# A change to a kernel

A Trainium2 kernel in raw Bass for eight cores. Each change is traced through the code before it is run; then its result is given, and at the end why.

## The inputs

From the reference program:

~~~python
kernel_name = 'mk_recurrent_d1_jaxref_r8_4ffe1e'
~~~

The reference program's inputs, by name, type and shape, before any split over the cores:

~~~text
L0_attn_hidden_states: float32 [1, 1024, 512]
L0_attn_q_a_w: float32 [512, 192]
L0_attn_q_a_norm_w: float32 [192]
L0_attn_q_b_w: float32 [192, 6144]
L0_attn_kv_a_w: float32 [512, 128]
L0_attn_kv_a_norm_w: float32 [64]
L0_attn_kv_b_w: float32 [64, 8192]
L0_attn_o_w: float32 [4096, 512]
L0_attn_idx_wq_w: float32 [512, 2048]
L0_attn_idx_wk_w: float32 [512, 128]
L0_attn_idx_weights_w: float32 [512, 16]
L0_ffn_W_base: float32 [512, 512]
L0_ffn_b_base: float32 [512]
L0_ffn_W_router: float32 [8, 512]
L0_ffn_lora_A: float32 [8, 16, 512]
L0_ffn_lora_B: float32 [8, 512, 16]
~~~

## The kernel

This version passes the check below. Parts that the changes do not touch are left out, as marked.

~~~python
from contextlib import ExitStack
import concourse.bass as bass
from concourse import mybir
F32 = mybir.dt.float32
F32R = mybir.dt.float32r
F16 = mybir.dt.float16
BF16 = mybir.dt.bfloat16
I32 = mybir.dt.int32
U32 = mybir.dt.uint32
ALU = mybir.AluOpType
ACT = mybir.ActivationFunctionType
AX = mybir.AxisListType.X
NCORES = 8
P = 128
S, HID = 1024, 512
NT = S // P
HC = HID // P
H, NOPE, ROPE, VD = 32, 128, 64, 128
QR, KVR = 192, 64
Q2 = QR - P
IH, ID, TOPK = 16, 128, 128
E, R = 8, 16
EPS = 1e-5
ROWS = S // NCORES
NQ, RB = 8, ROWS // 8
ORDER = [0, 7, 1, 6, 2, 5, 3, 4]
HALF = ROWS // 2
NHP = IH // 2
NGRP, GH = 4, 8
NB, BH = 4, 8
BP = BH // 2
TILES = NGRP * NQ
CIW, CRT, CLO = QR, QR + IH, QR + IH + E
NOWN = CLO + E * R
SCALE = float(NOPE + ROPE) ** -0.5
IW_SCALE = float(IH) ** -0.5 * float(ID) ** -0.5
LORA_SCALE = 2.0
FUTURE = -3.0e38
TAKEN = -3.4e38
BAR = -3.2e38
MASKED = -1.0e30
ROUNDS = TOPK // 8
SWAP = [i ^ 1 for i in range(32)]
NBUF = 4
SRING = 6
def extent(b):
    return P * (b + 1)
def block_of(i):
    return ORDER[i % NQ]
def mask_at(b):
    return sum(extent(k) for k in range(b))
def chunks_of(b):
    n = b + 1
    return [(0, n)] if n <= 4 else [(0, (n + 1) // 2), ((n + 1) // 2, n // 2)]
CHUNKS = [(i, b0, nb) for i in range(TILES) for b0, nb in chunks_of(block_of(i))]
FIRST_CHUNK = [min(n for n, c in enumerate(CHUNKS) if c[0] == i) for i in range(TILES)]
LAST_CHUNK = [max(n for n, c in enumerate(CHUNKS) if c[0] == i) for i in range(TILES)]
MASK_PIECES = [(b, lo, min(lo + 512, extent(b))) for b in ORDER for lo in range(0, extent(b), 512)]
MASK_DONE = {b: max(m for m, piece in enumerate(MASK_PIECES) if piece[0] == b) + 1 for b in ORDER}
LATE_BATCHES = (2, 3)
NPAIR = H // 2
ROPE_AFTER = 10
EARLY_PAIRS = 14
# ... lines 64 to 67 left out
        for at, what in ((0, "pe"), (2, "c"), (3, "ph")):
# ... lines 69 to 73 left out
        for at, w in zip((0, 1, 3, 5, 7), work):
            fill_at.setdefault(NQ * (g + 1) + 1 + at, []).append(w)
    def scores(i):
        masks = [("m", m) for m, piece in enumerate(MASK_PIECES) if piece[0] == ORDER[i]] if i < NQ else []
        return [("s", i)] + masks
# ... lines 79 to 89 left out
    for at in sorted(fill_at):
        plan += fill_at[at]
    return plan
PLAN = attention_plan()
RING = ("m", "t", "ot", "vo")
RING_USES = [w for w in PLAN if w[0] in RING]
def build(nc, A):
    with ExitStack() as ctx:
        def sb(name, shape, dt=F32):
            return ctx.enter_context(nc.sbuf_tensor(name, shape, dt))
        def sem(name):
            return ctx.enter_context(nc.semaphore(name))
        ps = ctx.enter_context(nc.psum_tensor("ps", [P, 8, 512], F32))
# ... lines 103 to 110 left out
        ireg = sb("ireg", [P, HC * IH * ID])
        hreg = sb("hreg", [P, 2, BH * 256])
        pairw = sb("pairw", [P, 2, 2, BP * P])
        Wc = sb("Wc", [P, 2, 2, BP * P])
        Kh = [sb(f"K{k}h", [P, S], F32R) for k in "TF"]
        Kl = [sb(f"K{k}l", [P, S], F32R) for k in "TF"]
        Vhl = sb("Vhl", [P, NT, 2, KVR], F16)
        Qh = sb("Qh", [P, H * P], F32R)
        Ql = sb("Ql", [P, H * P], F32R)
        qT = sb("qT", [P, 2, P])
        acc = sb("acc", [P, S])
        Sm = sb("Sm", [P, 2, S])
# ... lines 123 to 125 left out
        pj = sb("pj", [P, NOWN])
        qn = sb("qn", [P, QR])
        hwsb = sb("hwsb", [P, E * R])
        hwT = sb("hwT", [P, P])
        ropeC = sb("ropeC", [P, P])
        ropeS = sb("ropeS", [P, P])
        OT = pairw[:, 0, :, :]
# ... lines 133 to 135 left out
        small = sb("small", [P, 304])
        den = sb("den", [P, TILES])
        rden = sb("rden", [P, TILES])
        nmax = sb("nmax", [P, TILES])
        top8 = sb("top8", [P, 8])
        xin = xreg[:, :].rearrange("p (t d) -> p t d", t=NT)
        WbT = xreg[:, 0:HC * HID].rearrange("p (c n) -> p c n", c=HC)
        at = HC * HID
        loraB = xreg[:, at:at + HID]; at += HID
        pjk = xreg[:, at:at + NT * P].rearrange("p (t n) -> p t n", t=NT); at += NT * P
        ktab = xreg[:, at:at + NT * ROPE].rearrange("p (t a n) -> p t a n", t=NT, a=2); at += NT * ROPE
        assert at <= NT * HID
        mrep = xreg[:, 0:mask_at(NQ) // 2].bitcast(BF16)
        assert mask_at(NQ) // 2 <= HC * HID + HID
        xnT = treg[:, :].rearrange("p (c s) -> p c s", c=HC)
        Kf = treg[:, 0:4 * 512].rearrange("p (a n) -> p a n", a=4)
        Pr = [treg[:, S:S + 512], treg[:, 0:S]]
        PTh = treg[:, 2 * S:2 * S + NBUF * 256].bitcast(F16).rearrange("p (a n) -> p a n", a=NBUF)
        PTl = treg[:, 3 * S:3 * S + NBUF * 256].bitcast(F16).rearrange("p (a n) -> p a n", a=NBUF)
        iqw = ireg[:, :].rearrange("p (j c n) -> p j c n", j=4, c=HC)
        Wvo = ireg[:, :].rearrange("p (k n) -> p k n", k=NPAIR)
        VOW = 2 * (HID + KVR)
        vow = [ireg[:, HC * IH * ID - (5 - k) * VOW:HC * IH * ID - (4 - k) * VOW] for k in range(5)]
        vow += [hreg[:, :, :].rearrange("p a n -> p (a n)")[:, k * VOW:(k + 1) * VOW] for k in range(3)]
        vow += [xreg[:, HC * HID + HID:HC * HID + HID + VOW]]
        headw = [hreg[:, k, :].rearrange("p (h n) -> p h n", h=BH) for k in range(2)]
        iqh, iql = Qh[:, 0:IH * P], Ql[:, 0:IH * P]
        ikh, ikl = Kh[0], Kl[0]
        upper = (cf, m1, m2)
        kcross = m1[:, :].rearrange("p (t n) -> p t n", t=NT)
        kbuf = Sm[:, :, :].rearrange("p a n -> p (a n)")[:, 0:NT * 192].rearrange("p (t n) -> p t n", t=NT)
        ktmp = Sm[:, :, :].rearrange("p a n -> p (a n)")[:, NT * 192:NT * 256].rearrange("p (t n) -> p t n", t=NT)
        keypos = Sm[:, 0, :]
        acc2 = [Sm[:, 1, HALF * 8:2 * HALF * 8], Sm[:, 0, :]]
        Sm2 = [Sm[:, 1, 0:512], Sm[:, 0, :]]
        xnown = Sm[:, 1, 0:HID]
        cmask = sb("cmask", [P, P], BF16)
        On = sb("On", [P, NQ, KVR])
        wqb = sb("wqb", [P, QR])
        bias = wearly[:, 0:HID]
        zbuf = wearly[:, HID:2 * HID]
        ebuf = wearly[:, 2 * HID:3 * HID]
        gate = zbuf
        yout = ebuf
        Qv = [q[:, :].rearrange("p (g b h r) -> p g b h r", g=NGRP, b=NQ, h=GH) for q in (Qh, Ql)]
        (s_xo, s_wown, s_ikw, s_kvw, s_const, s_wkcol, s_bias, s_wb) = map(
            sem, "s_xo s_wown s_ikw s_kvw s_const s_wkcol s_bias s_wb".split())
        s_x = [sem(f"s_x{k}") for k in range(4)]
        s_iqw = [sem(f"s_iqw{k}") for k in range(4)]
        s_pairw = [sem(f"s_pairw{k}") for k in range(2)]
        s_headw = [sem(f"s_headw{k}") for k in range(2)]
        s_vow = [sem(f"s_vow{k}") for k in range(len(vow))]
        s_out = sem("s_out")
        (s_init, s_ident, s_keypos, s_bn, s_mv, s_var, s_sd, s_rs, s_xn, s_xna, s_xt, s_xc, s_pj, s_pjc, s_vec, s_pool,
         s_ik, s_ikh, s_ikl, s_iq, s_iqh, s_iql, s_sc, s_relu, s_acc, s_upper, s_index) = map(sem, (
             "s_init s_ident s_keypos s_bn s_mv s_var s_sd s_rs s_xn s_xna s_xt s_xc s_pj s_pjc s_vec s_pool "
             "s_ik s_ikh s_ikl s_iq s_iqh s_iql s_sc s_relu s_acc s_upper s_index").split())
        (s_sq, s_ms, s_rt, s_qn, s_hw, s_logit, s_ex, s_qt, s_qtc, s_ckv, s_ckvc, s_ksq, s_kms, s_krt, s_krec, s_rk, s_lat, s_lat2, s_krope,
         s_vh, s_v, s_kt, s_kth, s_ktf, s_ktl, s_wc, s_wcc, s_c, s_cf, s_ch, s_cl, s_pe, s_rot, s_rope, s_ph, s_pl,
         s_ffn, s_zc, s_z, s_e, s_e1, s_re, s_top, s_mask, s_mrep, s_mrepc) = map(sem, (
             "s_sq s_ms s_rt s_qn s_hw s_logit s_ex s_qt s_qtc s_ckv s_ckvc s_ksq s_kms s_krt s_krec s_rk s_lat s_lat2 s_krope "
             "s_vh s_v s_kt s_kth s_ktf s_ktl s_wc s_wcc s_c s_cf s_ch s_cl s_pe s_rot s_rope s_ph s_pl "
             "s_ffn s_zc s_z s_e s_e1 s_re s_top s_mask s_mrep s_mrepc").split())
        (s_s, s_masked, s_exp, s_pt, s_hi, s_lo, s_av, s_rden, s_on, s_ott, s_ot, s_vo, s_voc, s_f, s_last, s_y) = map(sem, (
            "s_s s_masked s_exp s_pt s_hi s_lo s_av s_rden s_on s_ott s_ot s_vo s_voc s_f s_last s_y").split())
        block = ctx.enter_context(nc.Block())
        WCB = [(2, 3), (4, 5)]
        CB, PB = (6, 6, 7, 7), (7, 1, 7, 7)
        VOB = [7] + [(7, 0, 1)[p % 3] for p in range(NPAIR - 1)]
        FFNB = 0
        KTB = (2, 3, 4, 5)
        SBANK = [slice(2, 3), slice(0, 2)]
        TBANK, OBANK, FBANK, LASTBANK = (4, 5, 6), 3, 7, (0, 1)
        def places(b, part):
            hs = slice((b % 2) * BP, (b % 2) * BP + BP)
            even = slice(0, 64) if part == 0 else slice(64, P)
            odd = slice(64, P) if part == 0 else slice(0, 64)
            return (even, 2 * (b // 2), hs), (odd, 2 * (b // 2) + 1, hs)
        VOW_AT = (0, 1, 2, 3, 4, 8, 5, 6, 7, 2, 3, 4, 5, 6, 7, 8)
        VOW_LOADS = [VOW_AT[:p].count(at) + 1 for p, at in enumerate(VOW_AT)]
        VOW_FREE = [max((k for k in range(p) if VOW_AT[k] == at), default=None) for p, at in enumerate(VOW_AT)]
        IQB = (5, 6, 0, 1)
        LN_GROUPS = ((0, 1), (1, 5), (5, 9))
        LN_ACT = (3, 4, 7, 8)
        UNITS = [(hp, half, lo) for hp in range(NHP) for half, lo in ((0, 0), (1, 0), (1, 512))]
        @block.sync
        def _(sp):
            sp.dma_start(xown[:, :], A["xown"]).then_inc(s_xo, 16)
            sp.dma_start(wown, A["wown"]).then_inc(s_wown, 16)
            xv = A["x"].rearrange("(t p) d -> p t d", p=P)
            def key_rows(k):
                sp.dma_start(xin[:, 2 * k:2 * k + 2, :], xv[:, 2 * k:2 * k + 2, :]).then_inc(s_x[k], 16)
            def index_weights(j):
                sp.dma_start(iqw[:, j], A["iqw"][j]).then_inc(s_iqw[j], 16)
            key_rows(0)
            key_rows(1)
            index_weights(0)
            key_rows(2)
            sp.dma_start(ikw, A["ikw"]).then_inc(s_ikw, 16)
            key_rows(3)
            for dst, src in ((wqb[:, :], A["wq_norm"].partition_broadcast(P)), (ropeC[:, :], A["ropeC"]), (ropeS[:, :], A["ropeS"]),
                             (rowpos[:, :], A["rowpos"])):
                sp.dma_start(dst, src).then_inc(s_const, 16)
            for j in range(1, 4):
                index_weights(j)
            sp.dma_start(kvw, A["kvw"]).then_inc(s_kvw, 16)
            sp.wait_ge(s_init, 2)
            for half in range(2):
                for col in (half, 2):
                    sp.dma_start(wkcol[half * KVR:(half + 1) * KVR, col:col + 1],
                                 A["wkv_norm"].rearrange("(n a) -> n a", a=1)).then_inc(s_wkcol, 16)
            sp.wait_ge(s_xt, NT + 1)
            sp.dma_start(ktab, A["ktab"]).then_inc(s_wb, 16)
            for b in range(2):
                sp.dma_start(headw[b], A["headw"][b]).then_inc(s_headw[b], 16)
                sp.dma_start(pairw[:, b], A["pairw"][b]).then_inc(s_pairw[b], 16)
            sp.dma_start(WbT, A["WbT"]).then_inc(s_wb, 16)
            sp.dma_start(loraB, A["lora_B"]).then_inc(s_wb, 16)
            sp.wait_ge(s_pj, 1)
            sp.dma_start(bias, A["b_base"].partition_broadcast(P)).then_inc(s_bias, 16)
            def vo_weights(p):
                sp.dma_start(vow[VOW_AT[p]], A["vow"][p]).then_inc(s_vow[VOW_AT[p]], 16)
            sp.wait_ge(s_iq, 4)
            for p in range(5):
                vo_weights(p)
            for b in LATE_BATCHES:
                sp.wait_ge(s_wc, b - 1)
                sp.dma_start(headw[b % 2], A["headw"][b]).then_inc(s_headw[b % 2], 16)
            for b in LATE_BATCHES:
                sp.wait_ge(s_pe, b - 1)
                sp.dma_start(pairw[:, b % 2], A["pairw"][b]).then_inc(s_pairw[b % 2], 16)
            sp.wait_ge(s_lat, NT)
            sp.wait_ge(s_krope, 1)
            vo_weights(5)
            sp.wait_ge(s_wc, NB)
            for p in range(6, 9):
                vo_weights(p)
            for p in range(9, NPAIR):
                sp.wait_ge(s_vo, VOW_FREE[p] + 1)
                vo_weights(p)
            for k in range(2):
                sp.wait_ge(s_y, k + 1)
                sp.dma_start(A["out"][:, k * 256:(k + 1) * 256], yout[:, k * 256:(k + 1) * 256]).then_inc(s_out, 16)
            sp.wait_ge(s_out, 32)
        @block.gpsimd
        def _(pool):
            G = nc.gpsimd
            links = [0]
            def link(ins):
                links[0] += 1
                ins.then_inc(s_pool, 1)
                pool.wait_ge(s_pool, links[0])
            G.memset(ident[:, :], 0.0).then_inc(s_init, 1)
            G.memset(wkcol[:, :], 1.0).then_inc(s_init, 1)
            pool.wait_ge(s_init, 1)
            G.affine_select(out=ident[:, :], in_=ident[:, :], compare_op=ALU.not_equal, fill=1.0,
                            base=0, pattern=[[-1, P]], channel_multiplier=1).then_inc(s_ident, 1)
            G.iota(keypos.bitcast(I32), pattern=[[1, S]], base=0, channel_multiplier=0).then_inc(s_keypos, 1)
            G.iota(small[:, 280:288].bitcast(I32), pattern=[[1, E]], base=0, channel_multiplier=0).then_inc(s_keypos, 1)
            pool.wait_ge(s_ident, 1)
            G.tensor_copy(Sel[:, :, :].rearrange("p b (h r) -> p b h r", h=GH),
                          ident[:, :].rearrange("p (b r) -> p b r", b=NQ).unsqueeze(2).broadcast_to([P, NQ, GH, RB])).then_inc(s_init, 1)
            link(G.memset(acc[0:HALF, 512:S], FUTURE))
            def low_queries(b, part, full, s_high, s_low):
                pool.wait_ge(s_high, 2 * b + 2)
                for k, (pp, g, hs) in enumerate(places(b, part)):
                    G.tensor_tensor(Qv[1][pp, g, :, hs, :].rearrange("p b h r -> p h b r"),
                                    full[pp, :].rearrange("p (h b r) -> p h b r", h=BP, b=NQ),
                                    Qv[0][pp, g, :, hs, :].bitcast(F32).rearrange("p b h r -> p h b r"), ALU.subtract).then_inc(s_low, 1)
                    pool.wait_ge(s_low, 2 * b + k + 1)
            def rotate(b):
                m2v = m2[:, :].rearrange("p (h n) -> p h n", h=BP)
                pool.wait_ge(s_rot, 2 * b + 2)
                link(G.tensor_tensor(m2v, m2v, ropeS[:, :].unsqueeze(1).broadcast_to([P, BP, P]), ALU.mult))
                G.tensor_tensor(m1[:, :], m1[:, :], m2[:, :], ALU.add).then_inc(s_rope, 1)
                pool.wait_ge(s_rope, b + 1)
            def queries(b):
                rotate(b)
                low_queries(b, 0, cf, s_ch, s_cl)
                low_queries(b, 1, m1, s_ph, s_pl)
            pool.wait_ge(s_ckvc, 2)
            pool.wait_ge(s_index, 1)
            pool.wait_ge(s_wb, 48)
            kp = pjk[:, :, KVR:P].rearrange("p t (i a) -> p t i a", a=2)
            ro = kbuf[:, :, KVR:P].rearrange("p t (i a) -> p t i a", a=2)
            kt4 = kcross.rearrange("p t (i a) -> p t i a", a=2)
            cos, sin = ktab[:, :, 0, :], ktab[:, :, 1, :]
            G.tensor_tensor(ro[:, :, :, 0], kp[:, :, :, 0], cos, ALU.mult)
            G.tensor_tensor(ro[:, :, :, 1], kp[:, :, :, 1], cos, ALU.mult)
            G.tensor_tensor(kt4[:, :, :, 0], kp[:, :, :, 1], sin, ALU.mult)
            link(G.tensor_tensor(kt4[:, :, :, 1], kp[:, :, :, 0], sin, ALU.mult))
            G.tensor_tensor(ro[:, :, :, 0], ro[:, :, :, 0], kt4[:, :, :, 0], ALU.subtract)
            G.tensor_tensor(ro[:, :, :, 1], ro[:, :, :, 1], kt4[:, :, :, 1], ALU.add).then_inc(s_krope, 1)
            pool.wait_ge(s_kms, 1)
            pool.wait_ge(s_krec, 1)
            kms, krec, kr = small[:, 216:224], small[:, 232:240], small[:, 200:208]
            link(G.tensor_tensor(kr, krec, krec, ALU.mult))
            link(G.tensor_tensor(kr, kr, kms, ALU.mult))
            link(G.tensor_scalar(kr, kr, -0.5, 1.5, ALU.mult, ALU.add))
            G.tensor_tensor(kr, kr, krec, ALU.mult).then_inc(s_rk, 1)
            pool.wait_ge(s_vh, 1)
            pool.wait_ge(s_lat, NT)
            G.tensor_tensor(Vhl[:, :, 1, :], kbuf[:, :, 0:KVR], Vhl[:, :, 0, :], ALU.subtract).then_inc(s_v, 1)
            pool.wait_ge(s_v, 1)
            queries(0)
            for k in range(4):
                cols = slice((k % 2) * 512, (k % 2) * 512 + 512)
                pool.wait_ge(s_kth, k + 1)
                pool.wait_ge(s_ktf, k + 1)
                G.tensor_tensor(Kl[k // 2][:, cols], Kf[:, k, :], Kh[k // 2][:, cols].bitcast(F32), ALU.subtract).then_inc(s_ktl, 1)
                pool.wait_ge(s_ktl, k + 1)
            pool.wait_ge(s_zc, 1)
            pool.wait_ge(s_bias, 16)
            G.tensor_tensor(zbuf, zbuf, bias, ALU.add).then_inc(s_z, 1)
            pool.wait_ge(s_z, 1)
            queries(1)
            pool.wait_ge(s_e, 1)
            G.tensor_scalar(ebuf, ebuf, 1.0, None, ALU.add).then_inc(s_e1, 1)
            pool.wait_ge(s_e1, 1)
            for b in LATE_BATCHES:
                queries(b)
        @block.scalar
        def _(act):
            def copy(out, in_):
                return nc.scalar.activation(out, in_, ACT.Copy)
            def deviation(k):
                lo, hi = LN_GROUPS[k]
                act.wait_ge(s_var, k + 1)
                nc.scalar.activation(small[:, 32 + lo:32 + hi], small[:, 20 + lo:20 + hi], ACT.Sqrt).then_inc(s_sd, 1)
            def transposed(t):
                act.wait_ge(s_xt, t + 1)
                src = ps[:, t % 2, :].rearrange("p (c n) -> p c n", c=HC)
                copy(xoT[:, :, :] if t == 0 else xnT[:, :, (t - 1) * P:t * P], src).then_inc(s_xc, 1)
            def normed(t, group):
                act.wait_ge(s_rs, group)
                nc.scalar.activation(xin[:, t - 1, :], xin[:, t - 1, :], ACT.Identity, scale=small[:, 128 + t:129 + t],
                                     bias=small[:, 240 + t:241 + t]).then_inc(s_xna, 1)
            def index_queries(j):
                act.wait_ge(s_iq, j + 1)
                copy(iqh[:, j * 512:(j + 1) * 512], ps[:, IQB[j], :]).then_inc(s_iqh, 1)
# ... lines 376 to 393 left out
            act.wait_ge(s_pjc, 1)
            nc.scalar.activation(qn[:, :], pj[:, 0:QR], ACT.Square, accum_out=small[:, 48:49]).then_inc(s_sq, 1)
            transposed(7)
            transposed(8)
# ... lines 398 to 406 left out
            def index_heads(lo, hi):
                for u in range(3 * lo, 3 * hi):
                    act.wait_ge(s_sc, u + 1)
                    b = 2 + u % SRING
                    nc.scalar.activation(ps[:, b, :], ps[:, b, :], ACT.Relu).then_inc(s_relu, 1)
            index_heads(0, 4)
            act.wait_ge(s_qt, 1)
            copy(qT[:, 0, :], ps[:, 0, 0:P]).then_inc(s_qtc, 1)
            copy(qT[0:Q2, 1, :], ps[0:Q2, 0, P:2 * P]).then_inc(s_qtc, 1)
            copy(hwT[:, :], ps[:, 0, 2 * P:3 * P]).then_inc(s_qtc, 1)
            index_heads(4, NHP)
# ... lines 418 to 425 left out
            for t in range(NT):
                nc.scalar.activation(ktmp[:, t, :], pjk[:, t, 0:KVR], ACT.Square, accum_out=small[:, 208 + t:209 + t]).then_inc(s_ksq, 1)
            def products(b):
                act.wait_ge(s_wc, b + 1)
                if b >= 2:
                    act.wait_ge(s_c, b - 1)
                copy(Wc[:, b % 2, 0, :], ps[:, WCB[b % 2][0], :]).then_inc(s_wcc, 1)
                for a in range(2):
                    n = BP // 2 * P
                    copy(Wc[0:Q2, b % 2, 1, a * n:(a + 1) * n], ps[a * Q2:(a + 1) * Q2, WCB[b % 2][1], 0:n]).then_inc(s_wcc, 1)
            def high(b, part, full):
                for pp, g, hs in places(b, part):
                    copy(Qv[0][pp, g, :, hs, :].rearrange("p b h r -> p h b r"),
                         full[pp, :].rearrange("p (h b r) -> p h b r", h=BP, b=NQ)).then_inc(s_ch if part == 0 else s_ph, 1)
            def latent_queries(b):
                act.wait_ge(s_c, b + 1)
                if b:
                    act.wait_ge(s_cl, 2 * b)
                copy(cf[:, :], ps[:, CB[b], :]).then_inc(s_cf, 1)
                act.wait_ge(s_cf, b + 1)
                high(b, 0, cf)
            def rope_queries(b):
                act.wait_ge(s_rope, b + 1)
                high(b, 1, m1)
            def whole_and_high_keys(k):
                cols = slice((k % 2) * 512, (k % 2) * 512 + 512)
                scale = wkcol[:, k // 2:k // 2 + 1]
                act.wait_ge(s_kt, k + 1)
                nc.scalar.activation(Kh[k // 2][:, cols], ps[:, KTB[k], :], ACT.Copy, scale=scale).then_inc(s_kth, 1)
                nc.scalar.activation(Kf[:, k, :], ps[:, KTB[k], :], ACT.Copy, scale=scale).then_inc(s_ktf, 1)
            def vo_products(p, bank):
                act.wait_ge(s_vo, p + 1)
                nc.scalar.activation(Wvo[:, p, :], ps[:, bank, :], ACT.Copy, scale=wkcol[:, 2:3]).then_inc(s_voc, 1)
            products(0)
            products(1)
# ... lines 461 to 464 left out
            for t in range(NT):
                nc.scalar.activation(kbuf[:, t, 0:KVR], pjk[:, t, 0:KVR], ACT.Copy, scale=small[:, 200 + t:201 + t]).then_inc(s_lat, 1)
            act.wait_ge(s_lat, NT)
            copy(kbuf[:, :, P:192], kbuf[:, :, 0:KVR]).then_inc(s_lat2, 1)
            copy(Vhl[:, :, 0, :], kbuf[:, :, 0:KVR]).then_inc(s_vh, 1)
            products(2)
            products(3)
# ... lines 472 to 488 left out
            def exp(i):
                act.wait_ge(s_masked, i + 1)
                if i >= 2:
                    act.wait_ge(s_pt, LAST_CHUNK[i - 2] + 1)
                n = extent(block_of(i))
                nc.scalar.activation(Pr[i % 2][:, 0:n], Sm2[i % 2][:, 0:n], ACT.Exp, bias=nmax[:, i:i + 1], scale=-1.0,
                                     accum_out=den[:, i:i + 1]).then_inc(s_exp, 1)
            act.wait_ge(s_ktl, 4)
            use = 0
            for w in PLAN:
# ... lines 499 to 504 left out
                if w[0] not in RING:
                    continue
                bank = TBANK[use % len(TBANK)]
                use += 1
                if w[0] == "m":
                    b, lo, hi = MASK_PIECES[w[1]]
                    act.wait_ge(s_mrep, w[1] + 1)
                    copy(mrep[:, mask_at(b) + lo:mask_at(b) + hi], ps[:, bank, 0:hi - lo]).then_inc(s_mrepc, 1)
                    continue
                if w[0] == "t":
# ... lines 515 to 517 left out
                    if n >= NBUF:
                        act.wait_ge(s_av, n - NBUF + 1)
                    copy(PTh[:, n % NBUF, 0:nb * P], ps[:, bank, 0:nb * P]).then_inc(s_hi, 1)
                    if n == LAST_CHUNK[i] and i + 1 < TILES:
                        exp(i + 1)
                elif w[0] == "ot":
                    g = w[1]
                    act.wait_ge(s_ott, g + 1)
                    if g >= 2:
                        act.wait_ge(s_f, GH // 2 * (g - 1))
                    src = ps[:, bank, :].rearrange("p (b h r) -> p b h r", b=NQ // 2, h=GH)
                    dst = OT[:, g % 2].rearrange("p (h b r) -> p b h r", h=GH // 2, b=NQ)
                    for odd in range(2 if g < NGRP - 1 else 1):
                        for k in range(2):
                            copy(dst[k * KVR:(k + 1) * KVR, odd::2], src[odd * KVR:(odd + 1) * KVR, :, k * 4:k * 4 + 4]).then_inc(s_ot, 1)
                else:
                    vo_products(w[1], bank)
        @block.vector
        def _(dve):
            V = nc.vector
            links = [0]
            def link(ins):
                links[0] += 1
                ins.then_inc(s_vec, 1)
                dve.wait_ge(s_vec, links[0])
            def rsqrt_refine(out, x, root, t):
                link(V.reciprocal(t, root))
                link(V.tensor_tensor(out, t, t, ALU.mult))
                link(V.tensor_tensor(out, out, x, ALU.mult))
                link(V.tensor_scalar(out, out, -0.5, 1.5, ALU.mult, ALU.add))
                link(V.tensor_tensor(out, out, t, ALU.mult))
            stats, mv = small[:, 72:126], small[:, 0:18]
            def source(t):
                return xown[:, :] if t == 0 else xin[:, t - 1, :]
            def statistics(lo, hi):
                for t in range(lo, hi):
                    if t == 0:
                        dve.wait_ge(s_xo, 16)
                    else:
                        dve.wait_ge(s_x[(t - 1) // 2], 16)
                    V.bn_stats(stats[:, 6 * t:6 * t + 6], source(t)).then_inc(s_bn, 1)
                for t in range(lo, hi):
                    dve.wait_ge(s_bn, t + 1)
                    V.bn_aggr(mv[:, 2 * t:2 * t + 2], stats[:, 6 * t:6 * t + 6]).then_inc(s_mv, 1)
            def variance(k):
                lo, hi = LN_GROUPS[k]
                dve.wait_ge(s_mv, hi)
                V.tensor_scalar(small[:, 20 + lo:20 + hi], mv.rearrange("p (t a) -> p t a", a=2)[:, lo:hi, 1], EPS, None,
                                ALU.add).then_inc(s_var, 1)
            def deviation(k):
                lo, hi = LN_GROUPS[k]
                dve.wait_ge(s_sd, k + 1)
                dve.wait_ge(s_var, k + 1)
                rsqrt_refine(small[:, 128 + lo:128 + hi], small[:, 20 + lo:20 + hi], small[:, 32 + lo:32 + hi], small[:, 140 + lo:140 + hi])
            def normed(lo, hi):
                for t in range(lo, hi):
                    V.tensor_scalar(xnown if t == 0 else xin[:, t - 1, :], source(t), mv[:, 2 * t:2 * t + 1],
                                    small[:, 128 + t:129 + t], ALU.subtract, ALU.mult).then_inc(s_xn, 1)
            def centre(k):
                lo, hi = LN_GROUPS[k]
                V.scalar_tensor_tensor(small[:, 240 + lo:240 + hi], mv.rearrange("p (t a) -> p t a", a=2)[:, lo:hi, 0], -1.0,
                                       small[:, 128 + lo:128 + hi], ALU.mult, ALU.mult).then_inc(s_rs, 1)
# ... lines 580 to 601 left out
            def index_queries(j):
                cols = slice(j * 512, (j + 1) * 512)
                dve.wait_ge(s_iqh, j + 1)
                V.tensor_tensor(iql[:, cols], ps[:, IQB[j], :], iqh[:, cols].bitcast(F32), ALU.subtract).then_inc(s_iql, 1)
            index_queries(0)
            dve.wait_ge(s_sq, 1)
            V.tensor_scalar(small[:, 49:50], small[:, 48:49], 1.0 / QR, EPS, ALU.mult, ALU.add).then_inc(s_ms, 1)
            dve.wait_ge(s_pjc, 1)
            iw = small[:, 288:304].rearrange("p (a n) -> p a n", a=2)
# ... lines 611 to 618 left out
            def index_keys(k):
                cols = slice(k * 512, (k + 1) * 512)
                dve.wait_ge(s_ikh, k + 1)
                V.tensor_tensor(ikl[:, cols], ps[:, 3 + k, :], ikh[:, cols].bitcast(F32), ALU.subtract).then_inc(s_ikl, 1)
            index_keys(0)
            dve.wait_ge(s_rt, 1)
            dve.wait_ge(s_ms, 1)
            rsqrt_refine(small[:, 52:53], small[:, 49:50], small[:, 50:51], small[:, 53:54])
            V.scalar_tensor_tensor(qn[:, :], pj[:, 0:QR], small[:, 52:53], wqb[:, :], ALU.mult, ALU.mult).then_inc(s_qn, 1)
            def index_heads(lo, hi):
                for u in range(3 * lo, 3 * hi):
                    hp, half, key = UNITS[u]
                    a = acc2[half][:, key:key + 512]
                    dve.wait_ge(s_relu, u + 1)
                    if u >= 3:
                        dve.wait_ge(s_acc, u - 2)
                    V.scalar_tensor_tensor(a, ps[:, 2 + u % SRING, :], iw[:, half, hp:hp + 1], a, ALU.mult, ALU.add).then_inc(s_acc, 1)
# ... lines 636 to 664 left out
            def rotate(b):
                pe = ps[:, PB[b], :]
                dve.wait_ge(s_pe, b + 1)
                if b:
                    dve.wait_ge(s_pl, 2 * b)
                else:
                    dve.wait_ge(s_krope, 1)
                V.stream_shuffle(m2[:, :], pe, SWAP).then_inc(s_rot, 1)
                V.tensor_tensor(m1[:, :].rearrange("p (h n) -> p h n", h=BP), pe.rearrange("p (h n) -> p h n", h=BP),
                                ropeC[:, :].unsqueeze(1).broadcast_to([P, BP, P]), ALU.mult).then_inc(s_rot, 1)
            for k in range(ROUNDS):
# ... lines 676 to 678 left out
                if k == 3:
                    dve.wait_ge(s_ksq, NT)
                    V.tensor_scalar(small[:, 216:224], small[:, 208:216], 1.0 / KVR, EPS, ALU.mult, ALU.add).then_inc(s_kms, 1)
                if k == 4:
                    dve.wait_ge(s_krt, 1)
# ... lines 684 to 690 left out
            def masked(i):
                b = block_of(i)
                n = extent(b)
                if i < NQ:
                    dve.wait_ge(s_mrepc, MASK_DONE[b])
                dve.wait_ge(s_s, i + 1)
                if i >= 2:
                    dve.wait_ge(s_exp, i - 1)
                src = ps[:, SBANK[i % 2], :].rearrange("p a n -> p (a n)")[:, 0:n]
                V.tensor_tensor_reduce(Sm2[i % 2][:, 0:n], src, mrep[:, mask_at(b):mask_at(b) + n],
                                       -SCALE, 3.0e38, ALU.add, ALU.min, nmax[:, i:i + 1]).then_inc(s_masked, 1)
            def norm(i):
                dve.wait_ge(s_av, LAST_CHUNK[i] + 1)
                V.reciprocal(rden[:, i:i + 1], den[:, i:i + 1]).then_inc(s_rden, 1)
                dve.wait_ge(s_rden, i + 1)
                if i >= NQ:
                    dve.wait_ge(s_ott, i // NQ)
                V.tensor_scalar(On[:, block_of(i), :], ps[:, OBANK, 0:KVR], rden[:, i:i + 1], None,
                                ALU.mult).then_inc(s_on, 1)
            use = 0
            for w in PLAN:
                if w[0] in RING:
                    bank = TBANK[use % len(TBANK)]
                    use += 1
                if w[0] == "pe":
# ... lines 716 to 718 left out
                elif w[0] == "t":
                    n = w[1]
                    i, b0, nb = CHUNKS[n]
                    dve.wait_ge(s_hi, n + 1)
                    V.tensor_tensor(PTl[:, n % NBUF, 0:nb * P], ps[:, bank, 0:nb * P], PTh[:, n % NBUF, 0:nb * P],
                                    ALU.subtract).then_inc(s_lo, 1)
                elif w[0] == "av" and w[1] == LAST_CHUNK[CHUNKS[w[1]][0]]:
                    norm(CHUNKS[w[1]][0])
                elif w[0:2] == ("f", 0):
                    cols = slice(w[2] * P, (w[2] + 1) * P)
                    dve.wait_ge(s_e1, 1)
                    V.reciprocal(ebuf[:, cols], ebuf[:, cols]).then_inc(s_re, 1)
                    dve.wait_ge(s_re, w[2] + 1)
                    link(V.tensor_tensor(gate[:, cols], zbuf[:, cols], ebuf[:, cols], ALU.mult))
            dve.wait_ge(s_ott, NGRP)
            dve.wait_ge(s_f, GH // 2 * (NGRP - 2))
            src = ps[:, bank, :].rearrange("p (b h r) -> p b h r", b=NQ // 2, h=GH)
            dst = OT[:, (NGRP - 1) % 2].rearrange("p (h b r) -> p b h r", h=GH // 2, b=NQ)
            for k in range(2):
                V.tensor_copy(dst[k * KVR:(k + 1) * KVR, 1::2], src[KVR:P, :, k * 4:k * 4 + 4]).then_inc(s_ot, 1)
            dve.wait_ge(s_f, NPAIR - GH // 2)
            link(V.tensor_tensor(yout, ps[:, FBANK, :], gate, ALU.mult))
            link(V.tensor_tensor(yout, yout, xown[:, :], ALU.add))
            for k in range(2):
                cols = slice(k * 256, (k + 1) * 256)
                dve.wait_ge(s_last, k + 1)
                link(V.tensor_tensor(gate[:, cols], ps[:, LASTBANK[k], 0:256], gate[:, cols], ALU.mult))
                V.tensor_tensor(yout[:, cols], yout[:, cols], gate[:, cols], ALU.add).then_inc(s_y, 1)
        @block.tensor
        def _(pe):
            T = nc.tensor
            def mm(out, lhsT, rhs, start=True, stop=True):
                return T.matmul(out, lhsT, rhs, start=start, stop=stop)
            def own_projections():
                pe.wait_ge(s_wown, 16)
                pe.wait_ge(s_xc, 1)
                for c in range(HC):
                    last = mm(ps[:, 2, 0:NOWN], xoT[:, c, :], wown[:, c, :], c == 0, c == HC - 1)
                last.then_inc(s_pj, 1)
            def index_keys(k):
                pe.wait_ge(s_ikw, 16)
                pe.wait_ge(s_xc, 4 * k + 5)
                for c in range(HC):
                    last = mm(ps[:, 3 + k, :], ikw[:, c, :], xnT[:, c, k * 512:(k + 1) * 512], c == 0, c == HC - 1)
                last.then_inc(s_ik, 1)
            def transposes(t):
                if t in LN_ACT:
                    pe.wait_ge(s_xna, LN_ACT.index(t) + 1)
                else:
                    pe.wait_ge(s_xn, sum(k not in LN_ACT for k in range(t + 1)))
                if t >= 2:
                    pe.wait_ge(s_xc, t - 1)
                src = xnown if t == 0 else xin[:, t - 1, :]
                for c in range(HC):
                    last = T.transpose(ps[:, t % 2, c * P:(c + 1) * P], src[:, c * P:(c + 1) * P], ident[:, :])
                last.then_inc(s_xt, 1)
            pe.wait_ge(s_ident, 1)
            def index_queries(j):
                pe.wait_ge(s_iqw[j], 16)
                pe.wait_ge(s_xc, NT + 1 if j >= 2 else 1)
                out = ps[:, IQB[j], :].rearrange("p (n a h r) -> p n h a r", n=2, a=2, h=2)
                for k in range(4):
                    for c in range(HC):
                        last = mm(out[:, k // 2, k % 2], iqw[:, j, c, k * P:(k + 1) * P], xoT[:, c, :], c == 0, c == HC - 1)
                last.then_inc(s_iq, 1)
            transposes(0)
            own_projections()
            index_queries(0)
            for t in range(1, 5):
                transposes(t)
            index_queries(1)
            for t in range(5, NT + 1):
                transposes(t)
            index_keys(0)
            index_keys(1)
            def index_heads(lo, hi):
                for u in range(3 * lo, 3 * hi):
                    hp, half, key = UNITS[u]
                    pe.wait_ge(s_iql, max(hp // 2 + 1, 2))
                    pe.wait_ge(s_ikl, 2 if u else 1)
                    if u == 0:
                        pe.wait_ge(s_pjc, 1)
                    if u >= SRING:
                        pe.wait_ge(s_acc, u - SRING + 1)
                    out = ps[:, 2 + u % SRING, :]
                    q, keys = slice((2 * hp + half) * P, (2 * hp + half + 1) * P), slice(key, key + 512)
                    mm(out, iqh[:, q], ikh[:, keys], True, False)
                    mm(out, iql[:, q], ikh[:, keys], False, False)
                    mm(out, iqh[:, q], ikl[:, keys], False, True).then_inc(s_sc, 1)
            index_queries(2)
            index_queries(3)
            index_heads(0, 4)
            pe.wait_ge(s_iql, 3)
            pe.wait_ge(s_qn, 1)
            pe.wait_ge(s_hw, 1)
            T.transpose(ps[:, 0, 0:P], qn[:, 0:P], ident[:, :])
            T.transpose(ps[0:Q2, 0, P:2 * P], qn[:, P:QR], ident[:, :])
            T.transpose(ps[:, 0, 2 * P:3 * P], hwsb[:, :], ident[:, :]).then_inc(s_qt, 1)
            index_heads(4, 6)
            index_heads(6, NHP)
            pe.wait_ge(s_kvw, 16)
            pe.wait_ge(s_qtc, 3)
            pe.wait_ge(s_iql, 4)
            for t in range(NT):
                for c in range(HC):
                    last = mm(ps[:, t // 4, (t % 4) * P:(t % 4 + 1) * P], xnT[:, c, t * P:(t + 1) * P], kvw[:, c, :], c == 0, c == HC - 1)
                if t % 4 == 3:
                    last.then_inc(s_ckv, 1)
            def products(b):
                pe.wait_ge(s_headw[b % 2], 16 * (b // 2 + 1))
                if b < 2:
                    pe.wait_ge(s_acc, len(UNITS))
                else:
                    pe.wait_ge(s_wcc, 3 * (b - 1))
                w = headw[b % 2]
                for k in range(BH // 2):
                    for h in (k, k + BH // 2):
                        mm(ps[:, WCB[b % 2][0], h * KVR:(h + 1) * KVR], w[:, h, 0:P], w[:, h, QR:QR + KVR])
                    for a, h in enumerate((k, k + BH // 2)):
                        last = mm(ps[a * Q2:(a + 1) * Q2, WCB[b % 2][1], k * KVR:(k + 1) * KVR], w[:, h, P:QR], w[:, h, QR:QR + KVR])
                last.then_inc(s_wc, 1)
            def project(bank, w):
                for p in range(BP):
                    cols = slice(p * P, (p + 1) * P)
                    mm(ps[:, bank, cols], w[:, 0, cols], qT[:, 0, :], True, False)
                    last = mm(ps[:, bank, cols], w[0:Q2, 1, cols], qT[0:Q2, 1, :], False, True)
                return last
            def rope_queries(b):
                pe.wait_ge(s_pairw[b % 2], 16 * (b // 2 + 1))
                if b == 1:
                    pe.wait_ge(s_ckvc, 2)
                elif b == 2:
                    pe.wait_ge(s_voc, EARLY_PAIRS)
                elif b == 3:
                    pe.wait_ge(s_cf, 3)
                project(PB[b], pairw[:, b % 2]).then_inc(s_pe, 1)
            def latent_queries(b):
                pe.wait_ge(s_wcc, 3 * (b + 1))
                if b == 1:
                    pe.wait_ge(s_cf, 1)
                elif b:
                    pe.wait_ge(s_rot, 2 * b + 2)
                project(CB[b], Wc[:, b % 2]).then_inc(s_c, 1)
            def vo_products(p, bank):
                w = vow[VOW_AT[p]]
                pe.wait_ge(s_vow[VOW_AT[p]], 16 * VOW_LOADS[p])
                for k in range(2):
                    last = mm(ps[k * KVR:(k + 1) * KVR, bank, :], w[:, 2 * HID + k * KVR:2 * HID + (k + 1) * KVR], w[:, k * HID:(k + 1) * HID])
                last.then_inc(s_vo, 1)
            def early_vo_products(lo, hi):
                for p in range(lo, hi):
                    if VOB[p] in VOB[:p]:
                        pe.wait_ge(s_voc, max(k for k in range(p) if VOB[k] == VOB[p]) + 1)
                    elif VOB[p] == FFNB:
                        pe.wait_ge(s_zc, 1)
                    else:
                        pe.wait_ge(s_rot, 4 if p else 2)
                    vo_products(p, VOB[p])
            products(0)
            products(1)
            rope_queries(0)
            latent_queries(0)
            rope_queries(1)
            latent_queries(1)
            products(2)
            products(3)
            early_vo_products(0, 1)
            pe.wait_ge(s_krope, 1)
            pe.wait_ge(s_lat2, 1)
            pe.wait_ge(s_wcc, 3 * NB)
            for k in range(4):
                for t in range(4):
                    tile = (k % 2) * 4 + t
                    lo = 0 if k < 2 else KVR
                    last = T.transpose(ps[:, KTB[k], t * P:(t + 1) * P], kbuf[:, tile, lo:lo + P], ident[:, :])
                last.then_inc(s_kt, 1)
            pe.wait_ge(s_wb, 48)
            pe.wait_ge(s_ckvc, 1)
            for c in range(HC):
                mm(ps[:, FFNB, :], xoT[:, c, :], WbT[:, c, :], c == 0, False)
            mm(ps[:, FFNB, :], hwT[:, :], loraB, False, True).then_inc(s_ffn, 1)
            early_vo_products(1, EARLY_PAIRS)
            pe.wait_ge(s_init, 3)
            pe.wait_ge(s_ktf, 4)
            pe.wait_ge(s_zc, 1)
            pe.wait_ge(s_cf, 2)
            pe.wait_ge(s_rot, 4)
            def ring_free(use):
                if use < len(TBANK):
                    return
                w = RING_USES[use - len(TBANK)]
                if w[0] == "m":
                    pe.wait_ge(s_mrepc, w[1] + 1)
                elif w[0] == "t":
                    pe.wait_ge(s_lo, w[1] + 1)
                elif w[0] == "ot":
                    pe.wait_ge(s_ot, 4 * w[1] + 4)
                else:
                    pe.wait_ge(s_voc, w[1] + 1)
            use = 0
            for w in PLAN:
                if w[0] in RING:
                    ring_free(use)
                    bank = TBANK[use % len(TBANK)]
                    use += 1
                if w[0] == "m":
                    b, lo, hi = MASK_PIECES[w[1]]
                    pe.wait_ge(s_mask, 1 if hi <= 512 else 2)
                    mm(ps[:, bank, 0:hi - lo], Sel[:, b, :], maskb[:, lo:hi]).then_inc(s_mrep, 1)
                elif w[0] == "pe":
                    rope_queries(w[1])
                elif w[0] == "c":
                    latent_queries(w[1])
                elif w[0] == "ph":
                    continue
                elif w[0] == "s":
                    i = w[1]
                    if i == 0:
                        pe.wait_ge(s_cl, 4)
                        pe.wait_ge(s_pl, 4)
                        pe.wait_ge(s_ktl, 4)
                        pe.wait_ge(s_v, 1)
                    if i == 1:
                        pe.wait_ge(s_voc, EARLY_PAIRS)
                    if i == 2 * NQ:
                        pe.wait_ge(s_cl, 2 * NB)
# ... lines 945 to 950 left out
                    for lo in range(0, n, 512):
                        hi = min(lo + 512, n)
                        out = ps[:, SBANK[i % 2].start + lo // 512, 0:hi - lo]
                        mm(out, Qh[:, q], Kh[g % 2][:, lo:hi], True, False)
                        mm(out, Ql[:, q], Kh[g % 2][:, lo:hi], False, False)
                        last = mm(out, Qh[:, q], Kl[g % 2][:, lo:hi], False, True)
                    last.then_inc(s_s, 1)
                elif w[0] == "t":
                    n = w[1]
                    i, b0, nb = CHUNKS[n]
                    pe.wait_ge(s_exp, i + 1)
                    for k in range(nb):
                        last = T.transpose(ps[:, bank, k * P:(k + 1) * P], Pr[i % 2][:, (b0 + k) * P:(b0 + k + 1) * P], ident[:, :])
                    last.then_inc(s_pt, 1)
                elif w[0] == "av":
                    n = w[1]
                    i, b0, nb = CHUNKS[n]
                    pe.wait_ge(s_lo, n + 1)
                    if i:
                        pe.wait_ge(s_on, i)
                    out = ps[:, OBANK, 0:KVR]
                    for k in range(nb):
                        first, final = b0 + k == 0, b0 + k == block_of(i)
                        mm(out, PTh[:, n % NBUF, k * P:(k + 1) * P], Vhl[:, b0 + k, 0, :], first, False)
                        mm(out, PTh[:, n % NBUF, k * P:(k + 1) * P], Vhl[:, b0 + k, 1, :], False, False)
                        last = mm(out, PTl[:, n % NBUF, k * P:(k + 1) * P], Vhl[:, b0 + k, 0, :], False, final)
                    last.then_inc(s_av, 1)
                elif w[0] == "ot":
                    g = w[1]
                    pe.wait_ge(s_on, NQ * (g + 1))
                    for k in range(NQ // 2):
                        last = T.transpose(ps[:, bank, k * P:(k + 1) * P], On[:, 2 * k:2 * k + 2, :].rearrange("p b d -> p (b d)"), ident[:, :])
                    last.then_inc(s_ott, 1)
                elif w[0] == "vo":
                    vo_products(w[1], bank)
                else:
                    _, g, j = w
                    pair = g * GH // 2 + j
                    pe.wait_ge(s_voc, pair + 1)
                    pe.wait_ge(s_ot, 4 * g + 4)
                    mm(ps[:, FBANK, :], OT[:, g % 2, j * P:(j + 1) * P], Wvo[:, pair, :], pair == 0, pair == NPAIR - GH // 2 - 1).then_inc(s_f, 1)
            pe.wait_ge(s_ot, 4 * NGRP)
            pe.wait_ge(s_masked, TILES)
            for k in range(2):
                for j in range(GH // 2):
                    last = mm(ps[:, LASTBANK[k], 0:256], OT[:, (NGRP - 1) % 2, j * P:(j + 1) * P],
                              Wvo[:, NPAIR - GH // 2 + j, k * 256:(k + 1) * 256], j == 0, j == GH // 2 - 1)
                last.then_inc(s_last, 1)
def kernel(**inputs):
    import numpy as np
# ... lines 1001 to 1003 left out
    x = f["attn_hidden_states"].reshape(S, HID)
    qb = f["attn_q_b_w"].reshape(QR, H, NOPE + ROPE)
    kvb = f["attn_kv_b_w"].reshape(KVR, H, NOPE + VD)
    def by_chunk(w):
        return w.reshape(HC, P, -1).transpose(1, 0, 2)
    headw = np.concatenate([qb[:, :, :NOPE].transpose(2, 1, 0), kvb[:, :, :NOPE].transpose(2, 1, 0)], axis=2)
    headw = headw.reshape(P, NB, BH, QR + KVR).transpose(1, 0, 2, 3)
    qpe = qb[:, :, NOPE:].reshape(QR, H // 2, 2, ROPE)[:, :, ::-1].reshape(QR, NB, BP * P).transpose(1, 0, 2)
    pairw = np.zeros((NB, P, 2, BP * P), np.float32)
    pairw[:, :, 0], pairw[:, :Q2, 1] = qpe[:, :P], qpe[:, P:]
    inv = (np.float32(1.0) / np.float32(10000.0) ** (np.arange(0, ROPE, 2, dtype=np.float32) / np.float32(ROPE))).astype(np.float32)
    ang = np.arange(S, dtype=np.float32)[:, None] * inv[None, :]
    cos, sin = np.cos(ang).astype(np.float32), np.sin(ang).astype(np.float32)
    ropeC = np.tile(np.repeat(cos.T, 2, axis=0), (2, 1))
    ropeS = np.tile(np.stack([-sin.T, sin.T], axis=1).reshape(ROPE, S), (2, 1))
    order = [16 * (g // 2) + 2 * k + g % 2 for g in range(NGRP) for k in range(GH)]
    pairs = np.array(order).reshape(NGRP, 2, GH // 2).transpose(0, 2, 1).reshape(NPAIR, 2)
    ow = f["attn_o_w"].reshape(H, VD, HID)[pairs].transpose(0, 2, 1, 3).reshape(NPAIR, VD, 2 * HID)
    kvbv = kvb[:, :, NOPE:].transpose(1, 2, 0)[pairs].transpose(0, 2, 1, 3).reshape(NPAIR, VD, 2 * KVR)
    vow = np.concatenate([ow, kvbv], axis=2)
    shared = {
# ... lines 1025 to 1037 left out
    own = [{"xown": np.ascontiguousarray(x[r]), "ropeC": np.ascontiguousarray(ropeC[:, r]), "ropeS": np.ascontiguousarray(ropeS[:, r]),
            "rowpos": np.stack([r, np.concatenate([r[:HALF], nowhere]), np.concatenate([r[HALF:], nowhere])], axis=1).astype(np.float32)}
           for r in rows]
    nc = bacc.Bacc("TRN2", target_bir_lowering=False, num_devices=NCORES)
    aps = {name: nc.dram_tensor(f"in_{name}", a.shape, mybir.dt.from_np(a.dtype), kind="ExternalInput").ap()
           for name, a in {**shared, **own[0]}.items()}
    aps["out"] = nc.dram_tensor("out_0", (ROWS, HID), F32, kind="ExternalOutput").ap()
# ... lines 1045 to 1051 left out
~~~

## The check

Each version is built for the chip and then run in the instruction-level simulator with its race detector on. The run must end, and the outputs must be finite and agree with the reference within bounds. A version can fail by a data race, a semaphore race, a deadlock, NaN or inf, wrong values, a read of memory that it has not written, or a refusal by the build. The simulator fills memory that was never written with NaN and refuses most reads of bytes that still belong to an earlier tile. The race detector takes semaphore waits and drains, with what follows from them, as order. Queue order serves between TensorE's matmuls and transposes, except in the row-tile case below; on another engine it does not order a compute instruction's write after an earlier compute instruction's read, whatever the distance. It also counts as data races, when nothing orders them, two engines on one PSUM bank and 32-partition quadrant, reads included; two matmuls from different row tiles of one tiling mode into one bank and quadrant; and two Pool instructions in which different Q7 cores both read or both write the same 16 partitions, the cores being counted from each operand's start partition. A wait on an engine's compute instruction covers its earlier compute instructions. Most reads of SBUF or PSUM bytes last written under another tensor's name are refused, padding included.

## Change 1, to the kernel above

~~~diff
--- before.py
+++ after.py
@@ -198,6 +198,7 @@
              "s_ffn s_zc s_z s_e s_e1 s_re s_top s_mask s_mrep s_mrepc").split())
         (s_s, s_masked, s_exp, s_pt, s_hi, s_lo, s_av, s_rden, s_on, s_ott, s_ot, s_vo, s_voc, s_f, s_last, s_y) = map(sem, (
             "s_s s_masked s_exp s_pt s_hi s_lo s_av s_rden s_on s_ott s_ot s_vo s_voc s_f s_last s_y").split())
+        s_zero = sem("s_zero")
         block = ctx.enter_context(nc.Block())
         WCB = [(2, 3), (4, 5)]
         CB, PB = (6, 6, 7, 7), (7, 1, 7, 7)
@@ -296,6 +297,10 @@
             G.tensor_copy(Sel[:, :, :].rearrange("p b (h r) -> p b h r", h=GH),
                           ident[:, :].rearrange("p (b r) -> p b r", b=NQ).unsqueeze(2).broadcast_to([P, NQ, GH, RB])).then_inc(s_init, 1)
             link(G.memset(acc[0:HALF, 512:S], FUTURE))
+            G.memset(qT[Q2:P, 1, :], 0.0).then_inc(s_zero, 1)
+            pool.wait_ge(s_zero, 1)
+            G.memset(Wc[Q2:P, :, 1, :], 0.0).then_inc(s_zero, 1)
+            pool.wait_ge(s_zero, 2)
             def low_queries(b, part, full, s_high, s_low):
                 pool.wait_ge(s_high, 2 * b + 2)
                 for k, (pp, g, hs) in enumerate(places(b, part)):
@@ -831,9 +836,9 @@
                 else:
                     pe.wait_ge(s_wcc, 3 * (b - 1))
                 w = headw[b % 2]
+                for h in range(BH):
+                    mm(ps[:, WCB[b % 2][0], h * KVR:(h + 1) * KVR], w[:, h, 0:P], w[:, h, QR:QR + KVR])
                 for k in range(BH // 2):
-                    for h in (k, k + BH // 2):
-                        mm(ps[:, WCB[b % 2][0], h * KVR:(h + 1) * KVR], w[:, h, 0:P], w[:, h, QR:QR + KVR])
                     for a, h in enumerate((k, k + BH // 2)):
                         last = mm(ps[a * Q2:(a + 1) * Q2, WCB[b % 2][1], k * KVR:(k + 1) * KVR], w[:, h, P:QR], w[:, h, QR:QR + KVR])
                 last.then_inc(s_wc, 1)
@@ -841,7 +846,7 @@
                 for p in range(BP):
                     cols = slice(p * P, (p + 1) * P)
                     mm(ps[:, bank, cols], w[:, 0, cols], qT[:, 0, :], True, False)
-                    last = mm(ps[:, bank, cols], w[0:Q2, 1, cols], qT[0:Q2, 1, :], False, True)
+                    last = mm(ps[:, bank, cols], w[:, 1, cols], qT[:, 1, :], False, True)
                 return last
             def rope_queries(b):
                 pe.wait_ge(s_pairw[b % 2], 16 * (b // 2 + 1))
@@ -876,6 +881,7 @@
                     vo_products(p, VOB[p])
             products(0)
             products(1)
+            pe.wait_ge(s_zero, 2)
             rope_queries(0)
             latent_queries(0)
             rope_queries(1)
~~~

### Trace

1. The diff, hunk by hunk.
 - Hunk 1 adds the semaphore `s_zero`.
 - Hunk 2 adds two Pool memsets: `qT[Q2:P, 1, :]` (partitions 64 to 127, 128 columns) and `Wc[Q2:P, :, 1, :]` (partitions 64 to 127, 2 x 512 columns). Each increments `s_zero` and is followed by a Pool wait.
 - Hunk 3 reorders `products(b)`: the eight matmuls into bank `WCB[b % 2][0]` come first, then the eight into `WCB[b % 2][1]`.
 - Hunk 4 widens the second matmul in `project` from contraction 64 to 128, for pairw, Wc and qT.
 - Hunk 5 adds `pe.wait_ge(s_zero, 2)` before `rope_queries(0)`.

2. Semaphore. The first memset takes `s_zero` to 1, `pool.wait_ge(s_zero, 1)` holds, and the second takes it to 2. The increments are ordered by the wait, no DMA shares the semaphore, and nothing clears it. Value 2 can only mean that both memsets finished. The printed names come to about 120 semaphores, under the 256 on the core, of which some are reserved.

3. Can the Pool memsets race with each other or with neighbours? Both start at partition 64, so cores counted from the operand start differ from those of `ident` or `Sel`, which start at 0. In front stands `link(G.memset(acc[0:HALF, 512:S], FUTURE))`, whose wait on `s_pool` 1 covers the earlier iotas, the `Sel` copy and the other memsets. Between the two new ones stands the wait for 1, and behind them the wait for 2. No unfinished Pool instruction overlaps either. The operands are SBUF fp32, which Pool may write.

4. Can the memsets overwrite real data? ScalarE later writes `qT[:, 0, :]`, `qT[0:Q2, 1, :]`, `Wc[:, b % 2, 0, :]` and `Wc[0:Q2, b % 2, 1, ...]`. The memset of qT touches index 1, partitions 64 up; that of Wc touches index 1, partitions 64 up. The byte ranges are disjoint, and no order with ScalarE is needed. Both tensors have their own `sb(...)` allocation. A few declaration lines are left out; no printed line views qT or Wc under another name.

5. Who writes each newly read byte? For `rope_queries(b)`, w is `pairw[:, b % 2]`, so `w[64:128, 1, cols]` is new. The load `sp.dma_start(pairw[:, b], A["pairw"][b])` fills all partitions and both indices; the host has `pairw = np.zeros((NB, P, 2, BP * P), np.float32)` and at index 1 fills only `[:, :Q2, 1]`. Rows 64 to 127 are therefore zero. The wait on `s_pairw` is 16 for b=0 and 1, and 32 for b=2 and 3. For `latent_queries(b)`, rows 0 to 63 come from the copies (`s_wcc` at 3, 6, 9, 12), rows 64 to 127 from the memset. For qT, the low rows follow `pe.wait_ge(s_qtc, 3)`, the high rows `s_zero` 2. All `project` calls are issued after that last wait. The added product is 0 x 0, so no NaN and no changed value.

6. Does a later writer of pairw hit the wider read? The reload for b=2 waits `s_pe` 1, and that for b=3 waits `s_pe` 2, each incremented by the last matmul of the batch reading that slot. `OT = pairw[:, 0, :, :]` overwrites slot 0: OT index 1 writes rows 64 to 127 of the new region. attention_plan is partly left out, so the place of batch 2 is not fully visible. The same group's copies also write rows 0 to 63 of index 1, read by the very same matmuls before, and all these copies sit behind the one `act.wait_ge(s_ott, g + 1)`. The wider rows inherit that order.

7. Does the reorder in `products` break PSUM? For b=0, bank 2 receives h=0..7 at columns 0, 64, ..., 448, then bank 3 receives k=0..3 with a=0 on partitions 0 to 63 and a=1 on 64 to 127. Each has start and stop defaulted true, so none accumulates and cleared bits cost nothing. `last` is k=3, a=1, still the final matmul; matmuls complete in program order per the Trainium skill, so `s_wc` covers both banks. For b=2 the wait `s_wcc` 3 covers all three copies out of banks 2 and 3; for b=3 it is 6.

8. Row tiles. In `project` both matmuls now use contraction 128 from partition 0, with output on all 128 partitions, accumulating (True, then False) on the same columns. The shapes agree: `w[:, 1, cols]` is 128 x 128 and `qT[:, 1, :]` is 128 x 128. No differing row tiles meet in one bank here.

9. Deadlock? The memsets follow only the early Pool waits (`s_init`, `s_ident`, `s_pool`), none fed by TensorE. `s_zero` 2 always arrives.

10. Forecast: a pass. The riskiest new access is the read of `Wc[64:128, ..., 1, ...]` and `qT[64:128, 1, :]`, closed by `pe.wait_ge(s_zero, 2)`. What remains is the unseen declarations.

Verdict before the run: it passes the check (chance of passing: 93 in 100).

### Result

The version passed the check. It also gave the right result on a Trainium2 chip.

## Why change 1 passed

A near version failed with a data race:

~~~text
RaceCondition: Serialization hazard (Pool instruction with Q7 core 0 writing SBUF partitions 64-79 then Pool instruction with Q7 core 4 writing SBUF partitions 64-79): the earlier instruction is Pool instruction #14 and engine Pool is only synchronized with Pool instructions through #12 when the current instruction issues; two Q7 cores both reading, or both writing, the same 16 SBUF partitions at the same time can corrupt data and hang the Pool engine (seen on trn2 hardware). Make the Pool engine wait for the earlier instruction's completion before it issues the current one.
Earlier instruction:
[cut]
~~~

From that version to this one:

~~~diff
--- before.py
+++ after.py
@@ -299,5 +299,7 @@
             link(G.memset(acc[0:HALF, 512:S], FUTURE))
             G.memset(qT[Q2:P, 1, :], 0.0).then_inc(s_zero, 1)
+            pool.wait_ge(s_zero, 1)
             G.memset(Wc[Q2:P, :, 1, :], 0.0).then_inc(s_zero, 1)
+            pool.wait_ge(s_zero, 2)
             def low_queries(b, part, full, s_high, s_low):
                 pool.wait_ge(s_high, 2 * b + 2)
~~~

The easiest place to break is the Pool queue. Both added memsets start at partition 64 (`Q2` is 64), so core 0 writes partitions 64-79. Pool instructions on full-height operands start at partition 0, and there core 4 writes 64-79. The check's rule, repeated in the message, is that two Q7 cores both reading, or both writing, the same 16 partitions must be separated by a wait for completion or an explicit drain.

In front of the memsets, `link(G.memset(acc[0:HALF, 512:S], FUTURE))` already waits on `s_pool`. Behind them `pool.wait_ge(s_zero, 2)` holds Pool until both memsets are done, since a wait on an engine's compute instruction covers its earlier compute instructions.

The near version had the memsets and their increments, but neither Pool wait. Its message names core 0, then core 4, both writing 64-79, with the earlier instruction #14 and Pool synchronized only through #12. The earlier one is likely one of the two memsets. The later one is likely the first key-rope instruction, `G.tensor_tensor(ro[:, :, :, 0], kp[:, :, :, 0], cos, ALU.mult)`. The waits before it, on `s_ckvc`, `s_index` and `s_wb`, did not cover #14.

The two memsets start at the same partition, so the wait for 2 is the one that separates the core maps. A version with that wait alone is not run.

The new TensorE reads of the memset rows of `qT` and `Wc` are ordered by `pe.wait_ge(s_zero, 2)`.

The trace in hindsight. The forecast was right. Step 3 decided it: it counted cores from the operand start and named the `s_pool` wait in front and "the wait for 2" behind, though step 10 ranked the TensorE read as riskiest.

One reason in step 6 is false: "all these copies sit behind the one `act.wait_ge(s_ott, g + 1)`". For the last group, which also uses OT index 1, two copies are `V.tensor_copy` behind `dve.wait_ge(s_ott, NGRP)`.

Step 6 leaned on the partly left-out attention_plan, and steps 4 and 10 on left-out declarations; the pass settles both for the simulator. The semaphore count of about 120 recounts to 120 printed names, `s_zero` included.

To carry over. When Pool instructions starting at a non-zero partition are added, count the Q7 cores from each operand's start, and check that a completion wait separates them from Pool neighbours whose different cores write the same 16 partitions, on both sides.
